# A change to a kernel

A Trainium2 kernel in raw Bass. Each change is traced through the code before it is run; then its result is given, and at the end why.

## The kernel

This version passes the check below. Parts that the changes do not touch are left out, as marked.

~~~python
from contextlib import ExitStack
import concourse.bass as bass
from concourse import mybir
ALU = mybir.AluOpType
ACT = mybir.ActivationFunctionType
AX = mybir.AxisListType
F32 = mybir.dt.float32
BF16 = mybir.dt.bfloat16
I32 = mybir.dt.int32
F32R = mybir.dt.float32r
P = 128
# ... lines 12 to 17 stand in the diff
    return not isinstance(i, int) or 0 <= i * 2 + j + d < n
class Chain:
    def __init__(self, eng, sem, per_step):
        self.eng, self.sem, self.per_step = eng, sem, per_step
    def begin(self, step):
        self.base, self.n = step * self.per_step, 0
    def up(self, ins):
        ins.then_inc(self.sem, 1)
        self.n += 1
    def wait(self):
        self.eng.wait_ge(self.sem, self.base + self.n)
    def end(self):
        assert self.n == self.per_step
def build_layer(nc, x, Wq, Wk, Wv, Wg, Wgk, bgk, Wo, gnorm_w, gate_w, w1, b1, w2, b2, out):
    SEQS, SEQ, D = x.shape
    TOKENS = SEQS * SEQ
    TILES = TOKENS // P
    H = Wgk.shape[1]
    DK = Wq.shape[1] // H
    DV = Wv.shape[1] // H
    HV = H * DV
    EXP, _, FF = w1.shape
# ... lines 40 to 43 left out
    GROUPS = TILES // GT
    SUPER = GROUPS // 4
    HT = TILES // 2
    HC = HT * H
    LS = P // GT
    R = 8
    BLOCKS = TILES + EXP - 1
    TURNS = -(-BLOCKS // R)
    TAIL = BLOCKS - (TURNS - 1) * R
    ROWS = TURNS * R
    XW = D + 4
    CLEARS = 12
    BR = ROWS // CLEARS
    WB = FF + FC + D
    TE = TILES * EXP
    TH = TILES * H
    KC = TE // P
    BAND = (2 * KC - 1) * P
    x_t = x.rearrange("s (k p) d -> p (s k) d", p=P)
# ... lines 63 to 69 stand in the diff
            return ctx.enter_context(nc.sbuf_tensor(name, shape, dt))
        def ps(name, shape):
            return ctx.enter_context(nc.psum_tensor(name, shape, F32))
        def sem(name):
            return ctx.enter_context(nc.semaphore(name))
        ident = sb("ident", [P, P])
        centre = sb("centre", [P, P])
        upto = sb("upto", [P, P])
        sixteenth = sb("sixteenth", [P, P])
        neg_half_ident = sb("neg_half_ident", [P, P])
        one_col = sb("one_col", [P, 1])
        before = sb("before", [P, P], BF16)
        onesb = sb("onesb", [P, P], BF16)
        band_i = sb("band_i", [P, BAND], I32)
        band = sb("band", [P, BAND], BF16)
        iota_i = sb("iota_i", [P, P], I32)
        iota_f = sb("iota_f", [P, P])
        ids = sb("ids", [P, TILES], I32)
        rev_i = sb("rev_i", [P, EXP], I32)
# ... lines 89 to 108 left out
        x_all = sb("x_all", [P, TILES, XW])
        stats = sb("stats", [P, TILES, 6])
        msum = sb("msum", [P, TILES])
        mdif = sb("mdif", [P, TILES])
        msq = sb("msq", [P, TILES])
        vpe = sb("vpe", [P, TILES])
        rstd = x_all[:, :, D + 2]
        lg = sb("lg", [P, TILES, NL])
        lmax = sb("lmax", [P, TILES])
        d_all = sb("d_all", [P, TILES, EXP])
        ex = sb("ex", [P, TILES, EXP])
        sumex = sb("sumex", [P, TILES])
        z = sb("z", [P, HT, H])
        az = sb("az", [P, HC])
        ez = sb("ez", [P, HC])
        l1 = sb("l1", [P, HC])
        lnv = sb("lnv", [P, HT, H])
        g_half = sb("g_half", [P, HC])
# ... lines 127 to 133 stand in the diff
        onehot = sb("onehot", [P, TILES, EXP], BF16)
        count = sb("count", [P, KC], BF16)
        count_bc = sb("count_bc", [P, KC, P], BF16)
        tot_i = sb("tot_i", [P, EXP], I32)
        nb_i = sb("nb_i", [P, EXP], I32)
        cb = [sb(f"cb{q}", [P, 2 * EXP]) for q in range(2)]
        base = sb("base", [P, EXP])
        slot_f = sb("slot_f", [P, TILES, EXP])
        pos = sb("pos", [P, TILES])
        pos_i = sb("pos_i", [P, TILES], I32)
        blank = sb("blank", [P, BR, XW])
        isge = sb("isge", [P, BLOCKS, EXP - 1])
        be_f = sb("be_f", [P, BLOCKS])
        be = sb("be", [P, BLOCKS], I32)
        x_hi = [sb(f"x_hi{j}", [P, SEQ], F32R) for j in range(2)]
        x_lo = [sb(f"x_lo{j}", [P, SEQ], F32R) for j in range(2)]
        gcB = [sb(f"gcB{j}", [P, 2 * H, P]) for j in range(2)]
        E = [sb(f"E{j}", [P, 2, H * P]) for j in range(2)]
# ... lines 152 to 169 left out
        sidx = [sb(f"sidx{j}", [P, 1], I32) for j in range(R)]
        xg = [sb(f"xg{j}", [P, XW]) for j in range(R)]
        xgn = [sb(f"xgn{j}", [P, D]) for j in range(4)]
        xgT = [sb(f"xgT{j}", [P, P]) for j in range(2)]
        wbuf = [t[:].rearrange("p k n -> p (k n)")[:, 0:WB] for t in (gcB[0], gcB[1], E[0], E[1])]
        hid = [t[:].rearrange("p k (c n) -> p (k c) n", n=P) for t in (v_sb[0], th)]
        yb = [sb(f"yb{j}", [P, D]) for j in range(2)]
        yw = [sb(f"yw{j}", [P, D]) for j in range(R)]
        psQK = ps("psQK", [P, 512])
        psVG = ps("psVG", [P, 2, 512])
        psKS = ps("psKS", [P, 512])
        psA = ps("psA", [P, 2, 512])
        psO = ps("psO", [P, 512])
        psT = ps("psT", [P, 512])
        ps_terms = [psKS[:, 0:2 * HC], psT[:, P:P + 2 * HC]]
        lgT = [t[:].rearrange("p k n -> p (k n)") for t in (og, on)]
        x_loaded = [sem(f"x_loaded{g}") for g in range(GROUPS)]
        wr_loaded = sem("wr_loaded")
# ... lines 188 to 194 stand in the diff
        res_stored = [sem(f"res_stored{j}") for j in range(2)]
        xg_loaded = [sem(f"xg_loaded{j}") for j in range(R)]
        scattered = [sem(f"scattered{j}") for j in range(R)]
        pool_consts = sem("pool_consts")
        dve_stats = sem("dve_stats")
        rstd_ready = sem("rstd_ready")
        xt_ps_ready = sem("xt_ps_ready")
        xT_copied = sem("xT_copied")
        wr_centred = sem("wr_centred")
        wr_padded = sem("wr_padded")
        w_centred = sem("w_centred")
        w_hi_ready = sem("w_hi_ready")
        lgT_ps_ready = sem("lgT_ps_ready")
        lgT_copied = sem("lgT_copied")
        lg_ps_ready = sem("lg_ps_ready")
        lg_copied = sem("lg_copied")
        b1_ps_ready = sem("b1_ps_ready")
        b1_copied = sem("b1_copied")
        dve_route = sem("dve_route")
        act_decay = sem("act_decay")
# ... lines 215 to 225 left out
        dve_late = sem("dve_late")
        wo_scaled = sem("wo_scaled")
        sort_cleared = sem("sort_cleared")
# ... lines 229 to 232 left out
        qk_ready = sem("qk_ready")
# ... lines 234 to 240 left out
        oT_ps_ready = sem("oT_ps_ready")
        wo_ready = sem("wo_ready")
# ... lines 243 to 246 left out
        e_ready = sem("e_ready")
# ... lines 248 to 256 left out
        e_masked = sem("e_masked")
# ... lines 258 to 268 left out
        STATS_N = HT + 5
        DECAY_N = 6
        W_LOADS = 1 + EXP * (1 + FC)
        MS_N, Y_N = 2, 2
        LAST = SEQS - 1
        block = ctx.enter_context(nc.Block())
        @block.sync
        def _(sp):
            def load_x(g):
                sp.dma_start(x_all[:, g * GT:(g + 1) * GT, 0:D], x_t[:, g * GT:(g + 1) * GT, :]).then_inc(x_loaded[g], 16)
            for g in range(GROUPS - GT):
                load_x(g)
            sp.dma_start(bgk_bc[:], bgk.partition_broadcast(P)).then_inc(small_loaded, 16)
            for a in range(2):
                sp.dma_start(gn_col[a * DV:(a + 1) * DV, :], gnorm_w.rearrange("(d a) -> d a", a=1)).then_inc(small_loaded, 16)
            sp.dma_start(b1_rows[:], b1.rearrange("e (c f) -> (e c) f", f=P)).then_inc(small_loaded, 16)
            sp.dma_start(wo_raw[:], Wo.rearrange("(a p) d -> p a d", p=P)).then_inc(small_loaded, 16)
            for g in range(GROUPS - GT, GROUPS):
                load_x(g)
# ... lines 288 to 306 stand in the diff
            def store_res(i, j):
# ... lines 308 to 318 stand in the diff
                    sp.wait_ge(qe_ready, s + 1)
                    load_eq(i + 1, j)
                if inside(i, j, -3, SEQS):
                    store_res(*turn(i, j, -3, 2))
# ... lines 323 to 340 stand in the diff
                    clear(4 + j * 4 + k)
                step(2, j)
            with sp.Fori(3, 3 + EXP // 2) as i:
                for j in range(2):
                    step(i, j)
                    e = bass.ds((i - 3) * 2 + j, 1)
                    sp.dma_start(w1b[:, e, 0:FF], w1[e, :, :].rearrange("e d f -> d e f")).then_inc(w_loaded, 16)
            with sp.Fori(3 + EXP // 2, SEQS // 4 + 1) as i:
                for j in range(2):
                    step(i, j)
            sp.wait_ge(hi_ready, EXP * FC * D // SEQ)
            sp.wait_ge(lo_ready, EXP * FC * D // SEQ)
            with sp.Fori(SEQS // 4 + 1, SEQS // 4 + 1 + EXP // 2) as i:
                for j in range(2):
                    step(i, j)
# ... lines 356 to 364 stand in the diff
                    sp.wait_ge(dve_y, (b - R + 1) * Y_N)
                sp.dma_start(xg[j][:], sorted_dram[bass.ds(b * P, P), :]).then_inc(xg_loaded[j], 16)
            sp.wait_ge(placed, TILES * 16)
            for j in range(R):
                load_block(0, j)
            for s in range(SEQS - 2, SEQS + 1):
                step(s // 2, s % 2)
            for s in range(SEQS - 2, SEQS):
                store_res(s // 2, s % 2)
            with sp.Fori(1, TURNS - 1) as i:
                for j in range(R):
                    load_block(i, j)
            for j in range(TAIL):
                load_block(TURNS - 1, j)
            for j in range(2):
                sp.wait_ge(res_stored[j], SEQS // 2 * 16)
        @block.gpsimd
        def _(pool):
            c = [0]
# ... lines 384 to 405 left out
            const(nc.gpsimd.memset(onesb[:], 1.0))
            const(nc.gpsimd.memset(headmask[:], 0.0))
            const(nc.gpsimd.memset(qmask[:], 0.0))
            for q in range(2):
                const(nc.gpsimd.memset(cb[q][:, 0:EXP], 0.0))
            pool.wait_ge(pool_consts, c[0])
            const(nc.gpsimd.affine_select(out=upto[:], in_=upto[:], pattern=[[1, P]], compare_op=ALU.is_ge,
                                          fill=0.0, base=0, channel_multiplier=-1))
            const(nc.gpsimd.affine_select(out=neg_half_ident[:], in_=neg_half_ident[:], pattern=[[1, P]], compare_op=ALU.is_equal,
                                          fill=0.0, base=0, channel_multiplier=-1))
            const(nc.gpsimd.affine_select(out=before[:], in_=before[:], pattern=[[1, P]], compare_op=ALU.is_ge,
                                          fill=0.0, base=-1, channel_multiplier=-1))
            for h in range(H):
                pool.wait_ge(pool_consts, c[0])
                const(nc.gpsimd.memset(headmask[h * DK:(h + 1) * DK, h * DV:(h + 1) * DV], 1.0))
                const(nc.gpsimd.memset(qmask[h * DK:(h + 1) * DK, h % 2:h % 2 + 1], float(DK) ** -0.5))
            pool.wait_ge(pool_consts, c[0])
            const(nc.gpsimd.iota(iota_i[:], pattern=[[1, P]], base=0, channel_multiplier=0))
# ... lines 424 to 429 stand in the diff
                                        fill=0.0, base=-(KC - 1) * P - 1, channel_multiplier=-1).then_inc(band_made, 1)
            def mask_dec(i, j):
                s = i * 2 + j
                pool.wait_ge(e_ready, s + 1)
                pool.sem_inc(tick, 1)
                nc.gpsimd.affine_select(out=E[j][:], in_=E[j][:], pattern=[[0, 2 * H], [1, P]], compare_op=ALU.is_ge,
                                        fill=0.0, base=0, channel_multiplier=-1).then_inc(e_masked, 1)
            def rms_step(i, j):
                s = i * 2 + j
                pool.wait_ge(dve_ms, (s + 1) * MS_N)
                nc.gpsimd.tensor_tensor(rms[:], msn[:], neg_half[:, 0:2 * H], ALU.pow).then_inc(rms_ready, 1)
            def place_rows(t):
                if t < TILES:
                    pool.sem_inc(tick, 1)
                    nc.gpsimd.indirect_dma_start(out=sorted_dram, out_offset=bass.IndirectOffsetOnAxis(ap=pos_i[:, t:t + 1], axis=0),
# ... lines 445 to 468 stand in the diff
                b = i * R + j
                pool.wait_ge(dve_y, (b + 1) * Y_N)
                pool.wait_ge(sidx_ready, b + 1)
                pool.sem_inc(tick, 1)
                nc.gpsimd.indirect_dma_start(out=out_rows, out_offset=bass.IndirectOffsetOnAxis(ap=sidx[j][:], axis=0),
                                             in_=yw[j][:], in_offset=None, bounds_check=TOKENS - 1, oob_is_err=False,
                                             compute_op=ALU.add).then_inc(scattered[j], 16)
            for j in range(2):
                pool.wait_ge(res_stored[j], SEQS // 2 * 16)
            for j in range(R):
                scatter(0, j)
            with pool.Fori(1, TURNS - 1) as i:
                for j in range(R):
                    scatter(i, j)
            for j in range(TAIL):
                scatter(TURNS - 1, j)
            for j in range(R):
                pool.wait_ge(scattered[j], (TURNS if j < TAIL else TURNS - 1) * 16)
        @block.tensor
        def _(pe):
# ... lines 489 to 504 left out
            ps_lg = [psT, psT, psT, psT]
# ... lines 506 to 516 left out
            def logits_back(S):
# ... lines 518 to 520 left out
                if S == 2:
                    pe.wait_ge(act_decay, 5)
# ... lines 523 to 527 left out
            def decay_sums(a):
                pe.wait_ge(dve_route, ROUTE[f"g{a}"])
                pe.wait_ge(act_decay, a * DECAY_N + 3)
# ... lines 531 to 533 left out
                nc.tensor.matmul(psT[:, 0:P], g_half[:], upto[:], start=True, stop=False)
                nc.tensor.matmul(psT[:, 0:P], lnv[:].rearrange("p t h -> p (t h)"), neg_half_ident[:], start=False, stop=True).then_inc(pe_decay, 1)
# ... lines 536 to 540 left out
            def transpose_b1():
                pe.wait_ge(small_loaded, SMALL * 16)
                pe.wait_ge(lg_copied, 2)
                nc.tensor.transpose(psT[:, 3 * P:3 * P + EXP * FC], b1_rows[:], ident[0:EXP * FC, 0:EXP * FC]).then_inc(b1_ps_ready, 1)
            oh = onehot[:].rearrange("p t e -> p (t e)")
            def count_tokens():
                pe.wait_ge(dve_route, ROUTE["onehot"])
                for a in range(KC):
                    last = nc.tensor.matmul(psT[:, 2 * P + a:2 * P + a + 1], oh[:, a * P:(a + 1) * P], onesb[:, 0:1], start=True, stop=True)
                last.then_inc(count_ready, 1)
            def count_totals():
                pe.wait_ge(dve_route, ROUTE["count"])
                pe.wait_ge(band_made, 1)
                for a in range(KC):
                    last = nc.tensor.matmul(psT[:, 2 * P:2 * P + EXP], count_bc[:, a, :], band[:, BAND - EXP:BAND], start=(a == 0), stop=(a == KC - 1))
                last.then_inc(total_ready, 1)
            def slots(n):
                at = slice(n * TE // 2, (n + 1) * TE // 2)
                pe.wait_ge(dve_route, ROUTE["count"])
                nc.tensor.matmul(psT[:, 2 * P:4 * P], before[:], oh[:, at], start=True, stop=False)
                for a in range(KC):
                    b = (KC - 1 - a) * P + n * TE // 2
                    last = nc.tensor.matmul(psT[:, 2 * P:4 * P], count_bc[:, a, :], band[:, b:b + TE // 2], start=False, stop=(a == KC - 1))
                last.then_inc(slot_ready, 1)
            def proj_qk(i, j):
# ... lines 566 to 569 left out
                if not (isinstance(i, int) and s == 0):
                    pe.wait_ge(qk_copied, s)
                    if isinstance(i, int) and s == 1:
# ... lines 573 to 578 left out
                last.then_inc(qk_ready, 1)
            def proj_vg(i, j):
                s = i * 2 + j
                parts = [(x_hi[j], w_hi), (x_hi[j], w_lo), (x_lo[j], w_hi)]
                if not (isinstance(i, int) and s == 0):
# ... lines 584 to 594 left out
            def scores(i, j):
                s = i * 2 + j
                if not (isinstance(i, int) and s == 0):
# ... lines 598 to 621 left out
            def outputs(i, j):
                s = i * 2 + j
                if not (isinstance(i, int) and s == 0):
# ... lines 625 to 632 left out
            def transpose_on(i, j):
                s = i * 2 + j
                pe.wait_ge(dve_on, (s + 1))
                if not (isinstance(i, int) and s == 0):
                    pe.wait_ge(res_ready, s)
                for k in range(2):
                    for a in range(2):
                        last = nc.tensor.transpose(psT[:, (2 * k + a) * P:(2 * k + a + 1) * P], on[:, k, a * P:(a + 1) * P], ident[:])
                last.then_inc(oT_ps_ready, 1)
            def project_out(i, j):
                s = i * 2 + j
                pe.wait_ge(oT_copied, s + 1)
                for k in range(2):
                    for a in range(2):
                        last = nc.tensor.matmul(psT[:, k * D:(k + 1) * D], oT[:, 2 * k + a, :], wo_sb[:, a, :],
                                                start=(a == 0), stop=(a == 1))
                last.then_inc(wo_ready, 1)
            def step(i, j, extra=None):
                if inside(i, j, 0, SEQS):
                    first_keys(i, j)
                    scores(i, j)
                if inside(i, j, 1, SEQS):
                    proj_qk(*turn(i, j, 1, 2))
                    proj_vg(*turn(i, j, 1, 2))
                if inside(i, j, 0, SEQS):
                    state(i, j)
                if inside(i, j, -2, SEQS):
                    project_out(*turn(i, j, -2, 2))
                if extra:
                    extra()
                if inside(i, j, 0, SEQS):
                    outputs(i, j)
                if inside(i, j, -1, SEQS):
                    transpose_on(*turn(i, j, -1, 2))
            xT_flat = xT_all[:].rearrange("p s n -> p (s n)")
            pe.wait_ge(first_consts, 3)
            for a in range(8):
                nc.tensor.matmul(psT[:, 0:P], ident[:], ident[:], start=True, stop=True)
# ... lines 671 to 721 left out
            pe.wait_ge(act_decay, DECAY_N + 5)
# ... lines 723 to 725 left out
            step(1, 0, extra=count_tokens)
            step(1, 1, extra=count_totals)
            step(2, 0, extra=lambda: slots(0))
            step(2, 1, extra=lambda: slots(1))
            with pe.Fori(3, SEQS // 2 - 1) as i:
                for j in range(2):
                    step(i, j)
            last = SEQS // 2 - 1
            step(last, 0)
            psXT = [psQK, psKS]
            psY = [psA[:, 0, :], psA[:, 1, :]]
            def transpose_rows(i, j):
                b = i * R + j
                pe.wait_ge(xgn_ready, b + 1)
                if not (isinstance(i, int) and b < 2):
                    pe.wait_ge(xgT_copied, b - 1)
                nc.tensor.transpose(psXT[j % 2][:, 0:P], xgn[j % 4][:], ident[:]).then_inc(xgT_ps_ready, 1)
            def layer1(i, j):
# ... lines 744 to 746 left out
                if not (isinstance(i, int) and b < 2):
# ... lines 748 to 752 left out
            def layer2(i, j, e):
                b = i * R + j
                pe.wait_ge(gelu_done, b + 1)
                if isinstance(i, int) and b < 2:
# ... lines 757 to 759 left out
                for c in range(FC):
                    last = nc.tensor.matmul(psY[j % 2][:, 0:D], hid[j % 2][:, c, :],
                                            w2_sb[:, bass.ds(e, 1), c, :].rearrange("p a d -> p (a d)"),
                                            start=(c == 0), stop=(c == FC - 1))
                last.then_inc(y_ready, 1)
            def expert_of(b):
                return pe.value_load(be[0:1, bass.ds(b, 1)], min_val=0, max_val=EXP - 1)
            def block_step(i, j, back=True):
# ... lines 768 to 770 left out
                if not (isinstance(i, int) and i * R + j + 1 >= BLOCKS):
                    transpose_rows(*turn(i, j, 1, R))
                if back:
                    layer2(*turn(i, j, -1, R), e)
            pe.wait_ge(dve_late, LATE + 4)
# ... lines 776 to 796 left out
            with pe.Fori(1, TURNS - 1) as i:
# ... lines 798 to 803 left out
        def _(act):
# ... lines 805 to 812 left out
            def copy_xT(g):
                act.wait_ge(xt_ps_ready, g + 1)
                nc.scalar.copy(xT_flat[:, g * GT * P:(g + 1) * GT * P], psA[:, g % 2, :]).then_inc(xT_copied, 1)
            def pad_wr():
                act.wait_ge(wr_centred, 1)
                act.wait_ge(first_consts, 6)
                nc.scalar.copy(wr_pad[:, 0:NL], psVG[:, 1, 0:NL]).then_inc(wr_padded, 1)
            def w_high():
                act.wait_ge(w_centred, 1)
                nc.scalar.copy(w_hi[:, 0:2 * P], psQK[:, 0:2 * P]).then_inc(w_hi_ready, 1)
                nc.scalar.copy(w_hi[:, 2 * P:2 * P + HV], psVG[:, 0, 0:HV]).then_inc(w_hi_ready, 1)
                nc.scalar.activation(w_hi[:, 2 * P + HV:], psVG[:, 0, HV:2 * HV], ACT.Copy, scale=0.5).then_inc(w_hi_ready, 1)
            ps_lgT = [psO, psKS, psO, psO]
            def copy_lgT(S):
                act.wait_ge(lgT_ps_ready, S + 1)
                if S >= 2:
                    act.wait_ge(lg_ps_ready, S - 1)
                nc.scalar.copy(lgT[S % 2], ps_lgT[S][:]).then_inc(lgT_copied, 1)
            def copy_lg(S):
                act.wait_ge(lg_ps_ready, S + 1)
                n = GT * GT
                nc.scalar.copy(lg[:, S * n:(S + 1) * n, :].rearrange("p (g k) n -> p g k n", k=GT),
                               psT[:].rearrange("p (k g n) -> p g k n", g=GT, n=LS)[:, :, :, 0:NL]).then_inc(lg_copied, 1)
            def log_var(a):
                act.wait_ge(dve_stats, (a + 1) * STATS_N)
                nc.scalar.activation(lnv[:], vpe[:, a * HT:(a + 1) * HT].unsqueeze(2).to_broadcast([P, HT, H]), ACT.Ln).then_inc(act_decay, 1)
            def inv_std(a):
                act.wait_ge(act_decay, a * DECAY_N + 1)
                nc.scalar.activation(rstd[:, a * HT:(a + 1) * HT], lnv[:, :, 0], ACT.Exp, scale=-0.5).then_inc(rstd_ready, 1)
            def log_gate(a):
                act.wait_ge(dve_route, ROUTE[f"az{a}"])
                nc.scalar.activation(ez[:], az[:], ACT.Exp, scale=-1.0).then_inc(act_decay, 1)
                act.wait_ge(act_decay, a * DECAY_N + 2)
# ... lines 846 to 852 stand in the diff
                act.wait_ge(dve_route, ROUTE[f"gdiff{a}"])
                nc.scalar.activation(e_k[:, a * HT:(a + 1) * HT, :].rearrange("p t h -> p (t h)"), gdiff[:, a * HC:(a + 1) * HC], ACT.Exp).then_inc(act_decay, 1)
            def copy_b1():
                act.wait_ge(pe_decay, 1)
                nc.scalar.copy(w1b[:, :, FF:FF + FC], psT[:, 3 * P:3 * P + EXP * FC].rearrange("p (e c) -> p e c", c=FC)).then_inc(b1_copied, 1)
            def soft_exps():
                act.wait_ge(dve_route, ROUTE["dr"])
                nc.scalar.activation(ex[:], d_all[:], ACT.Exp).then_inc(ex_ready, 1)
            ngcf = ngc[:].rearrange("p t h -> p (t h)")
            def copy_qk(i, j):
                s = i * 2 + j
                act.wait_ge(qk_ready, s + 1)
                if not (isinstance(i, int) and s == 0):
                    act.wait_ge(k0_ready, s)
                    act.wait_ge(a_ready, s * 2)
                for b in range(2):
                    nc.scalar.activation(qb[:, b, :], psQK[:, 0:SEQ], ACT.Identity, scale=qmask[:, b:b + 1])
                nc.scalar.copy(kT[:], psQK[:, SEQ:2 * SEQ]).then_inc(qk_copied, 1)
            def tanh(i, j):
                s = i * 2 + j
                act.wait_ge(vg_ready, s + 1)
                if not (isinstance(i, int) and s == 0):
                    act.wait_ge(gate_ready, s)
                for k in range(2):
                    last = nc.scalar.activation(th[:, k, :], psVG[:, k, HV:2 * HV], ACT.Tanh,
                                                scale=x_all[:, bass.ds(s * 2 + k, 1), D + 2:D + 3].rearrange("p a d -> p (a d)"))
                last.then_inc(th_ready, 1)
            def copy_v(i, j):
                s = i * 2 + j
                act.wait_ge(vg_ready, s + 1)
                if not (isinstance(i, int) and s < 2):
                    act.wait_ge(o_ready, s - 1)
                nc.scalar.copy(v_sb[j][:], psVG[:, :, 0:HV]).then_inc(v_copied, 1)
            def exp_dec(i, j):
                s = i * 2 + j
                act.wait_ge(gcB_loaded[j], (i + 1) * 16)
                if not (isinstance(i, int) and s < 2):
                    act.wait_ge(p_ready, (s - 1) * 2)
                for k in range(2):
                    for h in range(H):
                        last = nc.scalar.activation(E[j][:, k, h * P:(h + 1) * P], gcB[j][:, k * H + h, :], ACT.Exp,
                                                    bias=ngcf[:, bass.ds((s * 2 + k) * H + h, 1)])
                last.then_inc(e_ready, 1)
            def square(i, j):
                s = i * 2 + j
                act.wait_ge(o_ready, s + 1)
                if not (isinstance(i, int) and s == 0):
                    act.wait_ge(dve_ms, (s - 1) * MS_N + 1)
                nc.scalar.activation(sq[:].rearrange("p k n -> p (k n)"), psO[:], ACT.Square).then_inc(sq_ready, 1)
            def copy_oT(i, j):
                s = i * 2 + j
                act.wait_ge(oT_ps_ready, s + 1)
                if not (isinstance(i, int) and s == 0):
                    act.wait_ge(wo_ready, s)
                nc.scalar.copy(oT[:].rearrange("p a t -> p (a t)"), psT[:]).then_inc(oT_copied, 1)
            def split_hi(i, j):
                s = i * 2 + j
                nc.scalar.copy(x_hi[j][:], xT_all[:, bass.ds(s, 1), :].rearrange("p a n -> p (a n)")).then_inc(hi_ready, 1)
            def step(i, j):
                if inside(i, j, 1, SEQS):
                    split_hi(*turn(i, j, 1, 2))
                if inside(i, j, 0, SEQS):
                    exp_dec(i, j)
                if inside(i, j, -1, SEQS):
                    square(*turn(i, j, -1, 2))
                if inside(i, j, -2, SEQS):
                    copy_oT(*turn(i, j, -2, 2))
                if inside(i, j, 1, SEQS):
                    copy_qk(*turn(i, j, 1, 2))
                    tanh(*turn(i, j, 1, 2))
                    copy_v(*turn(i, j, 1, 2))
# ... lines 924 to 947 left out
            decay_rows(0)
# ... lines 949 to 973 left out
            decay_rows(1)
# ... lines 975 to 980 left out
            step(1, 0)
            step(1, 1)
            soft_exps()
            with act.Fori(2, SEQS // 2 - 1) as i:
                for j in range(2):
                    step(i, j)
            last = SEQS // 2 - 1
            for j in range(2):
                step(last, j)
            psXT = [psQK, psKS]
            def copy_rows(i, j):
                b = i * R + j
                act.wait_ge(xgT_ps_ready, b + 1)
                if not (isinstance(i, int) and b < 2):
                    act.wait_ge(h_ready, b - 1)
                nc.scalar.copy(xgT[j % 2][:], psXT[j % 2][:, 0:P]).then_inc(xgT_copied, 1)
            def gelu(i, j):
                b = i * R + j
                act.wait_ge(h_ready, b + 1)
                if not (isinstance(i, int) and b < 2):
                    act.wait_ge(y_ready, b - 1)
                if isinstance(i, int) and b < 2:
# ... lines 1003 to 1007 left out
            def block_step(i, j):
                if not (isinstance(i, int) and i * R + j + 1 >= BLOCKS):
                    copy_rows(*turn(i, j, 1, R))
# ... lines 1011 to 1024 left out
            with act.Fori(1, TURNS - 1) as i:
# ... lines 1026 to 1030 left out
        def _(dve):
# ... lines 1032 to 1048 left out
            def split_lo(i, j):
                s = i * 2 + j
                dve.wait_ge(hi_ready, s + 1)
                nc.vector.tensor_tensor(x_lo[j][:], xT_all[:, bass.ds(s, 1), :].rearrange("p a n -> p (a n)"), x_hi[j][:].bitcast(F32), ALU.subtract).then_inc(lo_ready, 1)
# ... lines 1053 to 1076 left out
            def decay_gates(a):
                dve.wait_ge(act_decay, a * DECAY_N + 3)
                then(nc.vector.scalar_tensor_tensor(g_half[:], zf, 0.0, l1[:], ALU.min, ALU.subtract), f"g{a}")
            def decay_terms(a):
                n = ngc[:, a * HT:(a + 1) * HT, :].rearrange("p t h -> p (t h)")
                dve.wait_ge(pe_decay, 2 * a + 2)
                if a == 1:
                    dve.wait_ge(act_decay, a * DECAY_N + 5)
# ... lines 1085 to 1097 left out
            def scale_logits():
                dve.wait_ge(rstd_ready, 2)
                then(nc.vector.tensor_tensor(d_all[:], d_all[:], bc(rstd[:].unsqueeze(2), [P, TILES, EXP]), ALU.mult), "dr")
# ... lines 1101 to 1105 left out
            def read_counts():
                dve.wait_ge(count_ready, 1)
                then(nc.vector.tensor_copy(count[:], psT[:, 2 * P:2 * P + KC]))
            def spread_counts():
                then(nc.vector.tensor_copy(count_bc[:], bc(count[:].unsqueeze(2), [P, KC, P])), "count")
            def read_totals():
                dve.wait_ge(total_ready, 1)
                then(nc.vector.tensor_scalar(tot_i[:], psT[:, 2 * P:2 * P + EXP], float(P - 1), None, ALU.add))
# ... lines 1114 to 1122 left out
            def read_slots(n):
                half = slice(n * HT, (n + 1) * HT)
                dve.wait_ge(slot_ready, n + 1)
                nc.vector.tensor_tensor(slot_f[:, half, :], psT[:, 2 * P:4 * P].rearrange("p (t e) -> p t e", e=EXP),
# ... lines 1127 to 1132 left out
            c_late = Chain(dve, dve_late, LATE + 4)
# ... lines 1134 to 1156 left out
            def mean_square(i, j):
# ... lines 1158 to 1162 left out
                if not (isinstance(i, int) and s == 0):
                    dve.wait_ge(rms_ready, s)
                c_ms.up(nc.vector.scalar_tensor_tensor(msn[:].rearrange("p (k h) -> p k h", h=H), ms[:].rearrange("p (k h) -> p k h", h=H), DV * RMS_EPS,
                                                       bc(vpe[:, bass.ds(s * 2, 2)].unsqueeze(2), [P, 2, H]), ALU.add, ALU.mult))
                c_ms.end()
            def take_q0():
                dve.wait_ge(qk_copied, 1)
                nc.vector.tensor_scalar(qe[0][:], psQK[:, P:SEQ], float(DK) ** -0.5, None, ALU.mult).then_inc(q0_taken, 1)
            def scale_q0():
                dve.wait_ge(eqB_loaded[0], 16)
                dve.wait_ge(q0_taken, 1)
                nc.vector.tensor_tensor(qe[0][:], qe[0][:], eqB[0][:], ALU.mult).then_inc(qe_ready, 1)
            def scale_q(i, j):
                s = i * 2 + j
                dve.wait_ge(eqB_loaded[j], (i + 1) * 16)
                dve.wait_ge(qk_copied, s + 1)
                if not (isinstance(i, int) and s < 2):
                    dve.wait_ge(o_ready, s - 1)
# ... lines 1181 to 1187 stand in the diff
                    dve.wait_ge(a_ready, s * 2 + r + 1)
                    nc.vector.tensor_tensor(pr[:, r, :].rearrange("p (k n) -> p k n", k=2), psA[:, r, :].rearrange("p (k n) -> p k n", k=2),
                                            E[j][:, :, r * SEQ:(r + 1) * SEQ], ALU.mult).then_inc(p_ready, 1)
            def decay_k(i, j):
                s = i * 2 + j
                dve.wait_ge(k0_ready, s + 1)
                nc.vector.tensor_tensor(kd[:].rearrange("p (h d) -> p h d", d=DK), psKS[:, 0:P].rearrange("p (h d) -> p h d", d=DK),
                                        bc(e_k[:, bass.ds(s * 2, 1), :].rearrange("p a h -> p (a h)").unsqueeze(2), [P, H, DK]), ALU.mult).then_inc(kd_ready, 1)
            def gated(i, j):
                s = i * 2 + j
                dve.wait_ge(sq_ready, s + 1)
                nc.vector.tensor_tensor(og[:].rearrange("p k n -> p (k n)"), psO[:], gate[j][:].rearrange("p k n -> p (k n)"), ALU.mult).then_inc(og_ready, 1)
            def normed(i, j):
                s = i * 2 + j
                dve.wait_ge(og_ready, s + 1)
                dve.wait_ge(rms_ready, s + 1)
                if not (isinstance(i, int) and s == 0):
                    dve.wait_ge(oT_ps_ready, s)
                nc.vector.tensor_tensor(on[:].rearrange("p k (h d) -> p (k h) d", d=DV), og[:].rearrange("p k (h d) -> p (k h) d", d=DV),
                                        bc(rms[:].unsqueeze(2), [P, 2 * H, DV]), ALU.mult).then_inc(dve_on, 1)
            def copy_state(i, j):
                s = i * 2 + j
                dve.wait_ge(s_ready, s + 1)
                if not (isinstance(i, int) and s == 0):
# ... lines 1212 to 1218 left out
            def residual(i, j):
                s = i * 2 + j
                dve.wait_ge(wo_ready, s + 1)
                if not (isinstance(i, int) and s < 2):
                    dve.wait_ge(res_stored[j], i * 16)
                nc.vector.tensor_tensor(res[j][:], psT[:, 0:2 * D].rearrange("p (k d) -> p k d", d=D), x_all[:, bass.ds(s * 2, 2), 0:D],
                                        ALU.add).then_inc(res_ready, 1)
            def step(i, j, aside=None, read=None):
                s = i * 2 + j
                if inside(i, j, 0, SEQS):
                    make_gate(i, j)
                if inside(i, j, 1, SEQS):
                    split_lo(*turn(i, j, 1, 2))
                if aside:
                    aside()
                if inside(i, j, -1, SEQS):
                    mean_square(*turn(i, j, -1, 2))
                if inside(i, j, 0, SEQS):
                    decay_k(i, j)
                    probs(i, j)
                if inside(i, j, -1, SEQS):
                    gated(*turn(i, j, -1, 2))
                if inside(i, j, 0, SEQS):
                    copy_state(i, j)
                if inside(i, j, -1, SEQS):
                    normed(*turn(i, j, -1, 2))
                if inside(i, j, 1, SEQS):
                    scale_q(*turn(i, j, 1, 2))
                if read:
                    read()
                if inside(i, j, -2, SEQS):
                    residual(*turn(i, j, -2, 2))
# ... lines 1251 to 1281 left out
            dve.wait_ge(act_decay, DECAY_N)
# ... lines 1283 to 1303 left out
            step(1, 0, aside=scale_logits, read=read_counts)
            step(1, 1, aside=spread_counts, read=read_totals)
            dve.wait_ge(act_decay, 2 * DECAY_N)
            step(2, 0, aside=block_starts, read=lambda: read_slots(0))
            step(2, 1, aside=row_terms, read=lambda: read_slots(1))
            step(3, 0, aside=positions)
            step(3, 1, aside=sort_data)
            step(4, 0, aside=block_experts)
            step(4, 1)
            c_late.end()
            with dve.Fori(5, SEQS // 2 - 1) as i:
                for j in range(2):
                    step(i, j)
            last = SEQS // 2 - 1
            step(last, 0)
            c_y = Chain(dve, dve_y, Y_N)
            psY = [psA[:, 0, :], psA[:, 1, :]]
            def expert_of(i, j):
                return dve.value_load(be[0:1, bass.ds(i * R + j, 1)], min_val=0, max_val=EXP - 1)
            def copy_w(i, j, e):
                b = i * R + j
                if isinstance(i, int) and b < 4:
                    dve.wait_ge(*[(e_ready, SEQS - 1), (e_ready, SEQS), (p_ready, SEQS * 2 - 2), (p_ready, SEQS * 2)][b])
                else:
                    dve.wait_ge(gelu_done, b - 3)
                nc.vector.tensor_copy(wbuf[j % 4], w1b[:, bass.ds(e, 1), :].rearrange("p a n -> p (a n)")).then_inc(w_copied, 1)
            def norm_rows(i, j):
                b = i * R + j
                dve.wait_ge(xg_loaded[j], (i + 1) * 16)
                if not (isinstance(i, int) and b < 4):
                    dve.wait_ge(xgT_ps_ready, b - 3)
                nc.vector.tensor_scalar(xgn[j % 4][:], xg[j][:, 0:D], xg[j][:, D + 2:D + 3], xg[j][:, D + 3:D + 4], ALU.mult, ALU.add).then_inc(xgn_ready, 1)
            def weigh(i, j):
                b = i * R + j
                c_y.begin(b)
                if not (isinstance(i, int) and i == 0):
# ... lines 1340 to 1346 left out
            def block_step(i, j, e):
                if not (isinstance(i, int) and i * R + j + 3 >= BLOCKS):
                    copy_w(*turn(i, j, 3, R), e)
                if not (isinstance(i, int) and i * R + j + 3 >= BLOCKS):
                    norm_rows(*turn(i, j, 3, R))
                if j + 1 < R and not (isinstance(i, int) and i * R + j + 4 >= BLOCKS):
                    e = expert_of(*turn(i, j, 4, R))
# ... lines 1354 to 1382 left out
            with dve.Fori(1, TURNS - 1) as i:
                e = expert_of(*turn(i, 0, 3, R))
# ... lines 1385 to 1390 left out
LATE = 5
SMALL = 5
PLACE_FROM = 7
# ... lines 1394 to 1396 left out
def kernel(**inputs):
# ... lines 1398 to 1403 left out
    for name in _INS:
        a = _np.ascontiguousarray(inputs[name])
        arrays[f"in_{name}_dram"] = a
        args.append(nc.dram_tensor(f"in_{name}_dram", a.shape, _mybir.dt.from_np(a.dtype), kind="ExternalInput").ap())
    shape = inputs["L0_attn_x"].shape
    args.append(nc.dram_tensor("out_0_dram", shape, _mybir.dt.float32, kind="ExternalOutput").ap())
# ... lines 1410 to 1412 left out
~~~

## The check

Each version is built for the chip and then run in the instruction-level simulator with its race detector on. The run must end, and the outputs must be finite and agree with the reference within bounds. A version can fail by a data race, a semaphore race, a deadlock, NaN or inf, wrong values, a read of memory that it has not written, or a refusal by the build. The simulator fills memory that was never written with NaN and refuses most reads of bytes that still belong to an earlier tile.

## Change 1, to the kernel above

~~~diff
--- before.py
+++ after.py
@@ -12,6 +12,8 @@
 LN_EPS = 1e-5
 RMS_EPS = 1e-5
 GATE_NORM = 16.0
+NEVER = -1e30
+GAP = 32
 def turn(i, j, d, n):
     return i + (j + d) // n, (j + d) % n
 def inside(i, j, d, n):
@@ -63,7 +65,9 @@
     out_rows = out.rearrange("s n d -> (s n) d")
     out_t = out.rearrange("s (k p) d -> p (s k) d", p=P)
     sorted_dram = nc.dram_tensor("sorted_rows", [ROWS * P, XW], F32).ap()
-    gc_dram = nc.dram_tensor("decay_rows", [TH, P], F32).ap()
+    gc_dram = nc.dram_tensor("decay_rows", [2 * 2 * H, P], F32).ap()
+    padded_dram = nc.dram_tensor("decay_rows_padded", [TH, 2 * P], F32)
+    masked_dram = [nc.dram_tensor(f"decay_masked{j}", [P, 2 * H * P + GAP + 1], F32) for j in range(2)]
     eq_dram = nc.dram_tensor("decay_exp_rows", [TH, P], F32).ap()
     with ExitStack() as ctx:
         def sb(name, shape, dt=F32):
@@ -127,7 +131,7 @@
         ngc = sb("ngc", [P, TILES, H])
         gdiff = sb("gdiff", [P, TH])
         e_k = sb("e_k", [P, TILES, H])
-        gcT = sb("gcT", [P, 2, P])
+        gcT = sb("gcT", [P, 2, 2 * P])
         eqT = sb("eqT", [P, 2, P])
         val = sb("val", [P, TILES, EXP])
         vmax = sb("vmax", [P, TILES])
@@ -188,7 +192,10 @@
         small_loaded = sem("small_loaded")
         proj_loaded = sem("proj_loaded")
         w_loaded = sem("w_loaded")
-        gc_stored = [sem(f"gc_stored{a}") for a in range(2)]
+        gc_stored = sem("gc_stored")
+        padded_stored = [sem(f"padded_stored{a}") for a in range(2)]
+        dec_masked = [sem(f"dec_masked{j}") for j in range(2)]
+        pad_made = sem("pad_made")
         eq_stored = [sem(f"eq_stored{a}") for a in range(2)]
         eqB_loaded = [sem(f"eqB_loaded{j}") for j in range(2)]
         gcB_loaded = [sem(f"gcB_loaded{j}") for j in range(2)]
@@ -288,19 +295,33 @@
             cleared = sorted_dram.rearrange("(p a n) c -> p a n c", p=P, n=BR)
             def clear(k):
                 sp.dma_start(cleared[:, k:k + 1, :, :].rearrange("p a n c -> p (a n) c"), blank[:]).then_inc(sort_cleared, 16)
-            gc_rows = gc_dram.rearrange("(a p) t -> p a t", p=P)
+            padded_rows = padded_dram.ap().rearrange("(a p) t -> p a t", p=P)
             eq_rows = eq_dram.rearrange("(a p) t -> p a t", p=P)
-            def store_decays(a):
-                sp.wait_ge(act_decay, a * DECAY_N + 4)
-                sp.dma_start(gc_rows[:, a, :], gcT[:, a, :]).then_inc(gc_stored[a], 16)
+            def store_first_rows():
+                sp.wait_ge(act_decay, 4)
+                sp.dma_start(gc_dram, gcT[0:2 * 2 * H, 0, 0:P]).then_inc(gc_stored, 16)
+            def store_exps(a):
                 sp.wait_ge(act_decay, a * DECAY_N + 5)
                 sp.dma_start(eq_rows[:, a, :], eqT[:, a, :]).then_inc(eq_stored[a], 16)
-            store_decays(0)
-            sp.wait_ge(gc_stored[0], 16)
+            def store_padded(a):
+                sp.wait_ge(act_decay, a * DECAY_N + 4)
+                sp.wait_ge(pad_made, 1)
+                sp.dma_start(padded_rows[:, a, :], gcT[:, a, :]).then_inc(padded_stored[a], 16)
+            ROW = 2 * H * P
+            def fill_gaps(j):
+                sp.dma_start(bass.AP(masked_dram[j], ROW, [[ROW + GAP + 1, P], [1, GAP + 1]]), gcT[:, 0, P:P + GAP + 1]).then_inc(dec_masked[j], 16)
+            def mask_rows(i, j):
+                s = i * 2 + j
+                sp.dma_start(masked_dram[j].ap()[:, 0:ROW].rearrange("p (r t) -> p r t", t=P),
+                             bass.AP(padded_dram, s * (2 * H * 2 * P), [[1, P], [2 * P, 2 * H], [1, P]])).then_inc(dec_masked[j], 16)
             def load_gc(i, j):
                 s = i * 2 + j
-                sp.dma_start(gcB[j][:].rearrange("p h t -> p (h t)"),
-                             gc_dram[bass.ds(s * 2 * H, 2 * H), :].rearrange("r t -> (r t)").partition_broadcast(P)).then_inc(gcB_loaded[j], 16)
+                if isinstance(i, int) and s < 2:
+                    src = gc_dram[bass.ds(s * 2 * H, 2 * H), :].rearrange("r t -> (r t)").partition_broadcast(P)
+                else:
+                    sp.wait_ge(dec_masked[j], (i + 1) * 16)
+                    src = bass.AP(masked_dram[j], 0, [[ROW + GAP, P], [1, ROW]])
+                sp.dma_start(gcB[j][:].rearrange("p h t -> p (h t)"), src).then_inc(gcB_loaded[j], 16)
             def load_eq(i, j):
                 s = i * 2 + j
                 sp.dma_start(eqB[j][:], eq_dram[bass.ds((s * 2 + 1) * H, H), :].unsqueeze(1).to_broadcast([H, DK, P])).then_inc(eqB_loaded[j], 16)
@@ -308,11 +329,20 @@
                 s = i * 2 + j
                 sp.wait_ge(res_ready, s + 1)
                 sp.dma_start(out_t[:, bass.ds(s * 2, 2), :], res[j][:]).then_inc(res_stored[j], 16)
+            store_first_rows()
+            store_exps(0)
+            sp.wait_ge(gc_stored, 16)
             load_gc(0, 0)
             sp.wait_ge(eq_stored[0], 16)
             load_eq(0, 0)
             load_gc(0, 1)
             load_eq(0, 1)
+            store_padded(0)
+            for j in range(2):
+                fill_gaps(j)
+            sp.wait_ge(padded_stored[0], 16)
+            for j in range(2):
+                mask_rows(1, j)
             def step(i, j):
                 s = i * 2 + j
                 if inside(i, j, 2, SEQS):
@@ -323,18 +353,23 @@
                 if inside(i, j, 2, SEQS):
                     sp.wait_ge(e_ready, s + 1)
                     load_gc(i + 1, j)
+                if not (isinstance(i, int) and s == 0) and inside(i, j, 3, SEQS):
+                    i1, j1 = turn(i, j, 1, 2)
+                    sp.wait_ge(gcB_loaded[j1], (i1 + 1) * 16)
+                    mask_rows(i1 + 1, j1)
             sp.wait_ge(blank_made, 2)
             step(0, 0)
             clear(0)
             clear(1)
             step(0, 1)
-            store_decays(1)
+            store_exps(1)
+            store_padded(1)
             clear(2)
             clear(3)
             step(1, 0)
             sp.dma_start(w1b[:, :, FF + FC:WB], b2.partition_broadcast(P)).then_inc(w_loaded, 16)
             step(1, 1)
-            sp.wait_ge(gc_stored[1], 16)
+            sp.wait_ge(padded_stored[1], 16)
             sp.wait_ge(eq_stored[1], 16)
             for j in range(2):
                 for k in range(4):
@@ -356,9 +391,11 @@
                     e = bass.ds((i - SEQS // 4 - 1) * 2 + j, 1)
                     for c in range(FC):
                         sp.dma_start(w2_sb[:, e, c, :], w2[e, c * P:(c + 1) * P, :].rearrange("e f d -> f e d")).then_inc(w_loaded, 16)
-            with sp.Fori(SEQS // 4 + 1 + EXP // 2, SEQS // 2 - 1) as i:
+            with sp.Fori(SEQS // 4 + 1 + EXP // 2, SEQS // 2 - 2) as i:
                 for j in range(2):
                     step(i, j)
+            for j in range(2):
+                step(SEQS // 2 - 2, j)
             def load_block(i, j):
                 b = i * R + j
                 if not (isinstance(i, int) and i == 0):
@@ -424,6 +461,7 @@
             const(nc.gpsimd.iota(ids[:], pattern=[[P, TILES]], base=0, channel_multiplier=1))
             const(nc.gpsimd.iota(rev_i[:], pattern=[[-1, EXP]], base=EXP, channel_multiplier=0))
             assert c[0] == POOL_CONSTS
+            nc.gpsimd.memset(gcT[:, :, P:2 * P], NEVER).then_inc(pad_made, 1)
             def finish_band():
                 pool.wait_ge(first_band, 1)
                 nc.gpsimd.affine_select(out=band[:], in_=band[:], pattern=[[1, BAND]], compare_op=ALU.is_ge,
@@ -445,24 +483,21 @@
                                                  in_=x_all[:, t, :], in_offset=None).then_inc(placed, 16)
             def step(s):
                 t = (s - PLACE_FROM) * 3
-                if s < SEQS:
-                    mask_dec(*divmod(s, 2))
-                if s == PLACE_FROM:
-                    pool.wait_ge(dve_late, LATE)
-                    pool.wait_ge(sort_cleared, CLEARS * 16)
-                if s >= PLACE_FROM and t < TILES:
-                    pool.wait_ge(qk_ready, s + 2)
-                    place_rows(t)
+                if s < 2:
+                    mask_dec(0, s)
                 if s >= 1:
                     if s >= 2:
                         pool.wait_ge(dve_on, s - 1)
                     rms_step(*divmod(s - 1, 2))
                 if s == 2:
                     finish_band()
-                if s >= PLACE_FROM and t + 1 < TILES:
-                    place_rows(t + 1)
-                    pool.wait_ge(oT_ps_ready, s)
-                    place_rows(t + 2)
+                if s == PLACE_FROM:
+                    pool.wait_ge(dve_late, LATE)
+                    pool.wait_ge(sort_cleared, CLEARS * 16)
+                if s >= PLACE_FROM and t < TILES:
+                    pool.wait_ge(wo_ready, s - 1)
+                    for k in range(3):
+                        place_rows(t + k)
             for s in range(SEQS + 1):
                 step(s)
             def scatter(i, j):
@@ -846,7 +881,7 @@
                 nc.scalar.activation(l1[:], ez[:], ACT.Ln, bias=one_col[:, 0:1]).then_inc(act_decay, 1)
             def decay_rows(a):
                 act.wait_ge(pe_decay, [1, 4][a])
-                nc.scalar.copy(gcT[:, a, :], psT[:, 0:P]).then_inc(act_decay, 1)
+                nc.scalar.copy(gcT[:, a, 0:P], psT[:, 0:P]).then_inc(act_decay, 1)
             def decay_exps(a):
                 nc.scalar.activation(eqT[:, a, :], psT[:, 0:P], ACT.Exp).then_inc(act_decay, 1)
             def decay_keys(a):
@@ -1181,7 +1216,10 @@
                 nc.vector.scalar_tensor_tensor(qe[j][:], psQK[:, P:SEQ], float(DK) ** -0.5, eqB[j][:], ALU.mult, ALU.mult).then_inc(qe_ready, 1)
             def probs(i, j):
                 s = i * 2 + j
-                dve.wait_ge(e_masked, s + 1)
+                if isinstance(i, int) and s < 2:
+                    dve.wait_ge(e_masked, s + 1)
+                else:
+                    dve.wait_ge(e_ready, s + 1)
                 if not (isinstance(i, int) and s == 0):
                     dve.wait_ge(o_ready, s)
                 for r in range(2):
~~~

### Trace

1. Hunks in order.
- Constants `NEVER`, `GAP = 32`.
- DRAM: `gc_dram` shrinks to `[4H, P]`; new `padded_dram [TH, 2P]` and `masked_dram[j] [P, 2HP+33]`.
- `gcT` widens to `[P, 2, 2P]`.
- Semaphores: a single `gc_stored`; new `padded_stored[a]`, `dec_masked[j]`, `pad_made`.
- SP: `store_decays` splits into `store_first_rows`, `store_exps`, `store_padded`; new `fill_gaps` and `mask_rows`; `load_gc` reads a skewed view of `masked_dram[j]` for s ≥ 2.
- SP prologue calls these; `step` gains a `mask_rows`; the last `Fori` trip is peeled.
- Pool: memset of `gcT[:, :, P:2P]`; `mask_dec` only for s < 2; `place_rows` regrouped behind `wo_ready`.
- ACT `decay_rows` writes `gcT[:, a, 0:P]`.
- DVE `probs` waits on `e_ready` for s ≥ 2.

2. Sizes. `psT[:, 2P:4P]` holds `TE // 2` columns, so TE = 512. `TH` rows are stored as `(a p)` with two values of a, so TH = 256. `psO` has 512 columns for 2·HV, and DK·H = P. With EXP = 8 this gives TILES = 64, H = 4, SEQS = 32; EXP is inferred, the shapes are left out. ROW = 1024, and the row pitch of `masked_dram` is 1057. `gcT` grows by 1 KiB per partition; the total cannot be formed.

3. Does the skew reproduce the mask? `mask_rows` writes masked[p][r·P+t] = padded flat[s·2H·2P + p + r·2P + t], which is padded[row r][p+t]: the decay value for p+t < P, else `NEVER`. `load_gc` reads flat p·1056 + c = p·1057 + (c − p). With c = rP + t:
- t ≥ p: masked[p][rP + t − p] = padded[r][t], the true value.
- t < p, r ≥ 1: masked[p][(r−1)P + P + t − p] = padded[r−1][P + t] = `NEVER`.
- t < p, r = 0: row p−1, column 1057 + t − p. For p − t ≤ 33 that is the gap 1024..1056, filled from `gcT[:, 0, P:P+33]`, `NEVER`. For p − t > 33, r = 7, t' = 161 + t − p, padded column (p−1) + t' = 160 + t ≥ 128, `NEVER`.
Exp of −1e30 plus a finite bias gives 0, and the old `affine_select` kept t − p ≥ 0. The values agree.

4. Bounds. The largest `mask_rows` source offset inside a sequence is 127 + 7·256 + 127 = 2046 < 2048. The largest skewed read is 127·1056 + 1023 = 135135 < 128·1057. `fill_gaps` ends at 1024 + 127·1057 + 32 = 135295, the last element. The overlapping pattern is on the source side, and each destination element is named once. All accesses stay in range.

5. Writers before first reads. `store_first_rows` waits `act_decay ≥ 4` (`decay_rows(0)`) and reads only columns 0:P, disjoint from the memset. `store_padded(a)` waits `act_decay ≥ a·6+4` and `pad_made ≥ 1`; `fill_gaps` follows `store_padded(0)` on SP and so follows that `pad_made` wait. The memset shares no bytes with the iotas before it on Pool. `mask_rows(1, j)` follows `sp.wait_ge(padded_stored[0], 16)`. Rows from 128 up belong to s ≥ 16, whose masks are issued long after `sp.wait_ge(padded_stored[1], 16)`. Each first read has an ordered writer.

6. Counts on `dec_masked[j]`. Prologue: `fill_gaps(j)` +16 and `mask_rows(1, j)` +16, in flight together, 32 in all.
- step(0,0): `load_gc(1,0)` waits `dec_masked[0] ≥ (1+1)·16 = 32`, the full total of both. No mask at s = 0.
- step(0,1): `load_gc(1,1)` waits 32 on `dec_masked[1]`; `turn(0,1,1,2)` = (1,0); waits `gcB_loaded[0] ≥ 32`; `mask_rows(2,0)` brings 48.
- step(1,0): `load_gc(2,0)` waits 48; turn = (1,1); waits `gcB_loaded[1] ≥ 32`; `mask_rows(2,1)`.
- Middle, step(8,1), s = 17: `load_gc(9,1)` waits 160; `mask_rows(10,0)` for sequence 20 after `gcB_loaded[0] ≥ 160`.
Two DMAs share the semaphore only in the prologue. The Trainium skill, "DMA: Bandwidth & Descriptors", warns that a partial count can be met by a second DMA in flight; 16 is never waited for here, only 32. Every later mask is issued after a wait on `gcB_loaded`, whose load itself followed the wait for the previous `dec_masked` total. No wait is ambiguous.

7. Write-after-read on `masked_dram[j1]`. The mask for sequence s+3 overwrites what the load for sequence s+1 read. That load is number i1+1 on `gcB_loaded[j1]`, and the line `sp.wait_ge(gcB_loaded[j1], (i1 + 1) * 16)` covers it. The next load on that semaphore is issued in the following step, so the count is exact.

8. Last trips. `inside` is true for a register i, so the loop must stop before s+3 reaches 32. The `Fori` now runs 13 to 14, one trip, i = 13: s = 26, 27, masks for 29, 30. Peeled step(14,0): s = 28, mask for 31. step(14,1): 29+3 = 32, skipped; it loads sequence 31, waiting (15+1)·16 = 256 = gap + 15 masks. Steps 30 to 32 have integer i and load nothing. Counts match to the end.

9. The removed `mask_dec` for s ≥ 2 took with it `pool.wait_ge(e_ready, s+1)`, a `tick` increment and `e_masked`. `probs` now waits `e_ready ≥ s+1` itself. Trips s = 0, 1 must be integer steps for the `e_masked` branch; the printed loop that runs `step` starts at i = 5 on DVE. `exp_dec` still waits `p_ready ≥ (s−1)·2` before rewriting `E[j]`; for s = 2, 3 that orders it after Pool's write, through `probs`. `gcB[j]` is reloaded after `sp.wait_ge(e_ready, s + 1)`. Any other wait on `e_masked` or `tick` would lie in lines left out; none is printed.

10. Do the Pool waits close a cycle? Step s waits `dve_on ≥ s−1`, `dve_ms ≥ 2s`, then `wo_ready ≥ s−1`. `wo_ready` reaches s−1 in PE step s, `project_out(s−2)`, which needs `oT_copied ≥ s−1` from ACT step s, which needs `transpose_on(s−2)` and `dve_on ≥ s−1`, which needs `rms_ready ≥ s−1` from Pool step s−1. All of it lies earlier. At s = 7, `rms_step(6)` now comes before `pool.wait_ge(dve_late, LATE)`; the `c_late` asides end by DVE step(4,0), s = 8. DVE step 7 needs `rms_ready ≥ 7`, given before that wait; its `sort_data` aside and step 8's `block_experts` come ahead of `mean_square(7)` and need nothing from Pool step 8. `sort_cleared` is complete in SP step(2,1). No cycle forms.

11. `place_rows`: s = 7..28 gives t = 0..63; t+k = 64, 65 are dropped by `if t < TILES`, so `placed` reaches 64·16. Reads of `x_all` and `pos_i` stay behind `dve_late`, and writes to `sorted_dram` behind `sort_cleared`. The dropped `qk_ready` and `oT_ps_ready` waits guarded no buffer these DMAs touch. All 64 scatters share `placed`, waited only at its total.

12. Legality. The new DMAs are plain fp32 copies from SP with contiguous last dims; `mask_rows` has 128·8 runs, 64 per engine plus one, far below 65,535. Where one has an SBUF side, that side takes partitions from dim 0; `mask_rows` has none. Inside `Fori`, `bass.AP(padded_dram, s * 2048, ...)` carries a register offset in a hand-built pattern; how the builder treats that, the Trainium skill does not say.

13. Weighing. No race, cycle or value fault follows from the printed lines. The riskiest new access is the skewed read of `masked_dram[j]`, closed by `sp.wait_ge(dec_masked[j], (i + 1) * 16)`, with its overwrite closed by the `gcB_loaded[j1]` wait. Residual risk lies in the register-offset pattern and in omitted lines. The version is expected to pass.

Verdict before the run: it passes the check (chance of passing: 77 in 100).

### Result

The version passed the check. It also gave the right result on a Trainium2 chip.

## Why change 1 passed

A near version read memory that it had not written, or went out of bounds:

~~~text
OOBError: RegAP byte_offset=262144 out of bounds for memref decay_rows_padded with byte size max_offset=262144
~~~

From that version to this one:

~~~diff
--- before.py
+++ after.py
@@ -392,7 +392,9 @@
                     for c in range(FC):
                         sp.dma_start(w2_sb[:, e, c, :], w2[e, c * P:(c + 1) * P, :].rearrange("e f d -> f e d")).then_inc(w_loaded, 16)
-            with sp.Fori(SEQS // 4 + 1 + EXP // 2, SEQS // 2 - 1) as i:
+            with sp.Fori(SEQS // 4 + 1 + EXP // 2, SEQS // 2 - 2) as i:
                 for j in range(2):
                     step(i, j)
+            for j in range(2):
+                step(SEQS // 2 - 2, j)
             def load_block(i, j):
                 b = i * R + j
~~~

The weak point is the last trip of SP's `step`, which issues `mask_rows` three sequences ahead. Its guard is `inside(i, j, 3, SEQS)`, and `inside` begins `not isinstance(i, int) or`, so it is true for every register `i` of an `sp.Fori`. This rule comes from the code: the guard cuts off only steps with an integer `i`.

`padded_dram` is `[TH, 2 * P]` fp32. The message's 262144 bytes give TH = 256. `mask_rows` starts at `s * (2 * H * 2 * P)` elements, so s = SEQS starts at exactly byte 262144, the offset in the message.

The near version ran `sp.Fori(..., SEQS // 2 - 1)`. With SEQS = 32 (inferred, shapes not printed), its last trip i = 14, j = 1 has s = 29. `turn` gives (15, 0), and `gcB_loaded[0] ≥ 256` is met by the load of sequence 30. `mask_rows(16, 0)` then reads sequence 32, at 32 · 8192 = 262144 bytes. The message names the tensor and offset, which fit this call.

The passing version ends the loop at `SEQS // 2 - 2` and runs `step(SEQS // 2 - 2, j)` with an integer i. There s = 28 masks sequence 31, and s = 29 is skipped because 32 < 32 fails. The result on the chip was also right.

The trace in hindsight. Step 8 decided it: `inside` is true for a register i, and the peeled step(14,1) skips sequence 32. Step 13 ranked the skewed read of `masked_dram[j]` as the riskiest access, while the near version broke at the loop bound. Step 4 bounded the source only inside one sequence and relied on step 8 for the largest s.

Step 2 inferred EXP, H and SEQS; the message confirms TH = 256 only. Steps 9 and 10 rested partly on left-out lines (`tick`, `e_masked`, the `c_late` asides). The pass settles those for this run, along with step 12's doubt about a register offset in a hand-built `bass.AP`, which built and ran.

To carry over. When a change adds a look-ahead access inside a hardware loop, check whether its bounds guard is evaluated for a register index. If the guard is always true there, compute the offset on the last trip against the tensor's size and confirm that enough trips are peeled.
